# A change to a kernel

A Trainium2 kernel in raw Bass. Each change is traced through the code before it is run; then its result is given, and at the end why.

## The inputs

From the reference program:

~~~python
kernel_name = 'mk_adaln_ffn_d1_seqx_r4_237bf5'
_drawn_inputs = setup_inputs
def setup_inputs(seed: int=0):
    np.random.seed(seed)
    _w = jnp.asarray
    def _rec_inputs():
        import jax
        import jax.numpy as jnp
        _rk = jax.random.key(seed)
        x = -7.109e-05 + 0.9999 * jax.random.normal(jax.random.fold_in(_rk, 1), (128, 64, 1024), jnp.float32)
        _lenS = 64 - jax.random.randint(jax.random.fold_in(_rk, 7), (128,), 0, max(1, 64 // 4) + 1, jnp.int32)
        _lenS2 = 64 - jax.random.randint(jax.random.fold_in(_rk, 8), (128,), 0, max(1, 64 // 4) + 1, jnp.int32)
        itok_B_0_15 = jax.random.randint(jax.random.fold_in(_rk, 11), (128,), 0, 16, jnp.int32)
        return (x, itok_B_0_15)
    x, itok_B_0_15 = _rec_inputs()
    def _L0_cond_setup():
        import jax, jax.numpy as jnp
        import numpy as np
        B, C, T = (64, 64, 1024)
        S, D = (16, 64)
        key = jax.random.key(seed)
        k1, k2, k3 = jax.random.split(key, 3)
        x = jax.random.normal(k1, (B, C, T), dtype=jnp.float32)
        condition = jax.random.randint(k2, (B,), 0, S, dtype=jnp.int64)
        bound = float(np.sqrt(6.0 / C))
        weights = jax.random.uniform(k3, (S, C, D), dtype=jnp.float32, minval=-bound, maxval=bound)
        return {'x': x, 'condition': condition, 'weights': weights}
    _L0_cond_all = _L0_cond_setup()
    _L0_cond_in = {k: v for k, v in _L0_cond_all.items() if k in ('weights',)}
    del _L0_cond_all
    def _L0_ffn_setup():
        import jax, jax.numpy as jnp
        import numpy as np
        B, S, IN, OUT = (4, 512, 1024, 1024)
        key = jax.random.key(seed)
        k_x, k_w, k_s, k_b = jax.random.split(key, 4)
        x = jax.random.normal(k_x, (B, S, IN), dtype=jnp.float16)
        w_q = jax.random.randint(k_w, (IN, OUT), -128, 128, dtype=jnp.int32).astype(jnp.int8)
        scale = (jax.random.uniform(k_s, (OUT,), dtype=jnp.float32) * 0.02 + 0.001).astype(jnp.float16)
        bias = jax.random.normal(k_b, (OUT,), dtype=jnp.float16)
        return {'x': x, 'w_q': w_q, 'scale': scale, 'bias': bias}
    _L0_ffn_all = _L0_ffn_setup()
    _L0_ffn_in = {k: v for k, v in _L0_ffn_all.items() if k in ('w_q', 'scale', 'bias')}
    del _L0_ffn_all
    return {'x': x, 'itok_B_0_15': itok_B_0_15, 'L0_cond_weights': _L0_cond_in['weights'], 'L0_ffn_w_q': _L0_ffn_in['w_q'], 'L0_ffn_scale': _L0_ffn_in['scale'], 'L0_ffn_bias': _L0_ffn_in['bias']}
def setup_inputs(seed=0):
    import zlib
    import numpy as np
    out = dict(_drawn_inputs(seed))
    spreads = {}
    factors = {}
    for name, (base, spread) in spreads.items():
        noise = np.random.default_rng([zlib.crc32(name.encode()), seed]).standard_normal(out[name].shape)
        drawn = base * np.exp(spread * noise) if base else spread * noise
        out[name] = jnp.asarray(drawn.astype(out[name].dtype))
    for name, factor in factors.items():
        out[name] = (out[name] * factor).astype(out[name].dtype)
    return out
~~~

## The kernel

This version passes the check below.

~~~python
import concourse.bass as bass
from concourse import mybir
from contextlib import ExitStack
def cond_ffn_residual(
    nc: bass.Bass,
    x: bass.AP,
    cond: bass.AP,
    cond_w: bass.AP,
    w_q_words: bass.AP,
    scale: bass.AP,
    bias: bass.AP,
    out: bass.AP,
):
    fp32 = mybir.dt.float32
    fp32r = mybir.dt.float32r
    fp16 = mybir.dt.float16
    int8 = mybir.dt.int8
    int32 = mybir.dt.int32
    ALU = mybir.AluOpType
    ACT = mybir.ActivationFunctionType
    P = 128
    Q = 32
    NQ = P // Q
    B, C, T = x.shape
    _, S, D = cond_w.shape
    O = bias.shape[0]
    BP = P // C
    PAIRS = B // BP
    KT = T // P
    TQ = T // NQ
    NH = 512
    HALVES = O // NH
    SLOTS = 4
    ROUNDS = PAIRS // SLOTS
    TWO = 2
    GP = HALVES * BP
    DMA = 16
    WARM = (5, 16)
    S3_LATE = 4
    WQ_BLOCKS = [(0, 2), (2, 4), (4, KT)]
    WQ_BLOCK_OF = [n for n, (lo, hi) in enumerate(WQ_BLOCKS) for _ in range(lo, hi)]
    GROUPS = [0, 2, 1, 3]
    LAST = PAIRS - 1
    END_PIECES = [slice(0, NH), slice(NH, NH + NH // 2), slice(NH + NH // 2, O)]
    EARLY = 5
    KH = KT // 2
    x_pairs = x.rearrange("(n b) c t -> n (b c) t", b=BP)
    out_pairs = out.rearrange("(n b) d o -> n (b d) o", b=BP)
    wq_tiles = w_q_words.rearrange("(g k t) o -> g t k o", g=NQ, t=Q)
    def rows(b):
        return slice(b * C, (b + 1) * C)
    def cols(h):
        return slice(h * NH, (h + 1) * NH)
    def exists(pair):
        return 0 <= pair < PAIRS if isinstance(pair, int) else True
    def at_least(eng, semaphore, value):
        if not isinstance(value, int) or value > 0:
            eng.wait_ge(semaphore, value)
    ctx = ExitStack()
    with ctx:
        def sb(name, shape, dt):
            return ctx.enter_context(nc.sbuf_tensor(name, shape, dt))
        def pb(name, shape, dt):
            return ctx.enter_context(nc.psum_tensor(name, shape, dt))
        def sem(name):
            return ctx.enter_context(nc.semaphore(name))
        cond_sb = sb("cond_sb", [1, B], int32)
        table = sb("table", [P, S, D], fp32)
        parts = sb("parts", [P, S, 3 * D], fp32r)
        wq_words = sb("wq_words", [P, KT, O // 4], int32)
        wq_sb = wq_words[:, :, :].bitcast(int8)
        w16 = sb("w16", [P, KT, O], fp16)
        w = sb("w", [P, KT, O], fp32r)
        scale_rows = sb("scale_rows", [P, O], fp16)
        one_row = sb("one_row", [P, P], fp16)
        bias_bc = sb("bias_bc", [P, O], fp16)
        table_load = sb("table_load", [P, 1], fp32)
        idle = sb("idle", [P, NH], fp16)
        xq = [sb(f"xq{s}", [P, NQ, TQ], fp32) for s in range(SLOTS)]
        xt = [sb(f"xt{s}", [P, KT, P], fp32) for s in range(TWO)]
        xt_hi = [sb(f"xt_hi{s}", [P, KT, P], fp32r) for s in range(TWO)]
        xt_lo = [sb(f"xt_lo{s}", [P, KT, P], fp32r) for s in range(TWO)]
        gg = [[sb(f"gg{s}_{b}", [P, O], fp32r) for b in range(BP)] for s in range(TWO)]
        cw = [[sb(f"cw{s}_{b}", [P, 2 * D], fp32r) for b in range(BP)] for s in range(TWO)]
        low = sb("low", [P, O], fp32)
        both = [sb(f"both{s}", [P, O], fp32) for s in range(TWO)]
        res = [sb(f"res{s}", [P, O], fp32) for s in range(SLOTS)]
        end_w = [sb(f"end_w_{n}", [P, P], fp32r) for n in ("hi", "lo")]
        end_g = [sb(f"end_g_{n}", [P, O], fp32r) for n in ("hi", "lo")]
        g_ps = [[pb(f"g_ps{s}_{h}", [P, NH], fp32) for h in range(HALVES)] for s in range(TWO)]
        o_ps = [pb(f"o_ps{b}", [P, O], fp32) for b in range(BP)]
        end_ps = g_ps[(LAST - 1) % TWO]
        s_cond = sem("cond_loaded")
        s_table = sem("table_loaded")
        s_scale = sem("scale_loaded")
        s_scale_zero = sem("scale_rows_zeroed")
        s_one = sem("one_row_ready")
        s_scale_ps = sem("scale_spread")
        s_bias = sem("bias_loaded")
        s_wq = [sem(f"wq_loaded{n}") for n in range(len(WQ_BLOCKS))]
        s_w16 = sem("w16_ready")
        s_w = sem("w_ready")
        s_idle = sem("idle_zeroed")
        s_thi = sem("table_high_ready")
        s_tlo = sem("table_low_ready")
        s_xq = [sem(f"xq_loaded{s}") for s in range(SLOTS)]
        s_x = [sem(f"x_loaded{s}") for s in range(SLOTS)]
        s_first = [{n: sem(f"pair{p}_first_half_{n}") for n in ("xt", "xt_hi", "xt_lo")} for p in range(TWO)]
        s_xt = sem("xt_ready")
        s_xthi = sem("xt_hi_ready")
        s_xtlo = sem("xt_lo_ready")
        s_g = sem("g_half_done")
        s_ghi = sem("g_hi_ready")
        s_glo = sem("g_lo_ready")
        s_cw = sem("cw_ready")
        s_o = sem("o_batch_done")
        s_low = sem("low_ready")
        s_both = sem("both_ready")
        s_xb = sem("x_plus_bias_ready")
        s_res = sem("result_ready")
        s_end_zero = sem("end_w_zeroed")
        s_end_w = sem("end_w_ready")
        s_end_hi = sem("end_g_hi_ready")
        s_end_lo = sem("end_g_lo_ready")
        s_end_o = sem("end_half_done")
        s_end_res = sem("end_piece_ready")
        s_last_out = sem("last_pair_half_stored")
        s_out = [sem(f"out_stored{s}") for s in range(SLOTS)]
        block = ctx.enter_context(nc.Block())
        def rounds(eng, period, extra):
            def one(r):
                for s in range(SLOTS):
                    period(r * SLOTS + s, s, r)
            one(0)
            with eng.Fori(1, ROUNDS - 1) as r:
                one(r)
            one(ROUNDS - 1)
            for s in range(extra):
                period(PAIRS + s, s, ROUNDS)
        @block.sync
        def _(sp):
            def pair_of(ap, pair):
                return ap[pair, :, :] if isinstance(pair, int) else (
                    ap[bass.ds(pair, 1), :, :].rearrange("a p t -> (a p) t"))
            def load_group(pair, s, g):
                sp.dma_start(xq[s][g * Q:(g + 1) * Q, :, :],
                             pair_of(x_pairs, pair)[:, g * TQ:(g + 1) * TQ].rearrange("(q c) t -> c q t", q=NQ)
                             ).then_inc(s_xq[s], DMA)
            def load_quarters(pair, s):
                for g in GROUPS:
                    load_group(pair, s, g)
            def load_x(pair, s):
                sp.dma_start(res[s][:, :], pair_of(x_pairs, pair)).then_inc(s_x[s], DMA)
            def load_wq(n, g):
                lo, hi = WQ_BLOCKS[n]
                sp.dma_start(wq_words[g * Q:(g + 1) * Q, lo:hi, :], wq_tiles[g, :, lo:hi, :]).then_inc(s_wq[n], DMA)
            sp.dma_start(scale_rows[0:Q, :], scale.rearrange("(a o) -> a o", a=1).to_broadcast([Q, O])
                         ).then_inc(s_scale, DMA)
            for n in range(TWO):
                for g in (2, 3):
                    load_wq(n, g)
                for g in (2, 3):
                    load_group(n, n, g)
            for g in GROUPS:
                load_wq(2, g)
            for b in range(BP):
                sp.dma_start(table[rows(b), :, :], cond_w).then_inc(s_table, DMA)
            sp.dma_start(cond_sb[:, :], cond.rearrange("(a b) -> a b", a=1)).then_inc(s_cond, DMA)
            load_quarters(2, 2)
            load_quarters(3, 3)
            sp.dma_start(bias_bc[:, :], bias.rearrange("(a o) -> a o", a=1).to_broadcast([P, O])
                         ).then_inc(s_bias, DMA)
            load_x(0, 0)
            def period(pair, s, r):
                if exists(pair + SLOTS):
                    sp.wait_ge(s_xt, pair + 1)
                    load_quarters(pair + SLOTS, s)
                if exists(pair + 1):
                    t = (s + 1) % SLOTS
                    at_least(sp, s_out[t], DMA * (r + (s + 1) // SLOTS))
                    load_x(pair + 1, t)
                if isinstance(pair, int) and pair - 2 >= LAST - 1:
                    if pair - 2 == LAST - 1:
                        for h in range(HALVES):
                            sp.wait_ge(s_res, LAST + h)
                            sp.dma_start(out_pairs[LAST - 1, :, cols(h)], res[(LAST - 1) % SLOTS][:, cols(h)]
                                         ).then_inc(s_last_out, DMA)
                    else:
                        for n, c in enumerate(END_PIECES):
                            sp.wait_ge(s_end_res, n + 1)
                            sp.dma_start(out_pairs[LAST, :, c], res[LAST % SLOTS][:, c]).then_inc(s_last_out, DMA)
                elif exists(pair - 2):
                    t = (s - 2) % SLOTS
                    sp.wait_ge(s_res, pair - 1)
                    sp.dma_start(pair_of(out_pairs, pair - 2), res[t][:, :]).then_inc(s_out[t], DMA)
            rounds(sp, period, 2)
            for s in range(SLOTS):
                sp.wait_ge(s_out[s], DMA * (ROUNDS - (s >= (LAST - 1) % SLOTS)))
            sp.wait_ge(s_last_out, DMA * (HALVES + len(END_PIECES)))
        @block.gpsimd
        def _(pool):
            def take_low(pair, two):
                pool.wait_ge(s_xt, pair + 1)
                pool.wait_ge(s_xthi, pair + 1)
                nc.gpsimd.tensor_tensor(xt_lo[two][:, :, :], xt[two][:, :, :], xt_hi[two][:, :, :].bitcast(fp32),
                                        ALU.subtract).then_inc(s_xtlo, 1)
            def add_both(pair, t, two, c):
                pool.wait_ge(s_xb, pair + 1)
                pool.wait_ge(s_both, BP * (pair + 1))
                nc.gpsimd.tensor_tensor(res[t][:, c], res[t][:, c], both[two][:, c], ALU.add).then_inc(s_res, 1)
            def add_bias(s, r):
                pool.wait_ge(s_x[s], DMA * (r + 1))
                nc.gpsimd.tensor_tensor(res[s][:, :], res[s][:, :], bias_bc[:, :], ALU.add).then_inc(s_xb, 1)
            def first_low(pair, ks):
                if ks.start >= KH:
                    pool.wait_ge(s_xthi, pair + 1)
                else:
                    pool.wait_ge(s_first[pair]["xt_hi"], 1)
                if pair == 0 and ks.start < KH:
                    pool.wait_ge(s_first[0]["xt"], 1)
                else:
                    pool.wait_ge(s_xt, pair + 1)
                nc.gpsimd.tensor_tensor(xt_lo[pair][:, ks, :], xt[pair][:, ks, :], xt_hi[pair][:, ks, :].bitcast(fp32),
                                        ALU.subtract).then_inc(s_xtlo if ks.start >= KH else s_first[pair]["xt_lo"], 1)
            for n in range(2):
                nc.gpsimd.memset(end_w[n][:, :].bitcast(fp32), 0.0).then_inc(s_end_zero, 1)
            first_low(0, slice(0, 2))
            first_low(0, slice(2, KH))
            first_low(0, slice(KH, KT))
            first_low(1, slice(0, 2))
            first_low(1, slice(2, KH))
            first_low(1, slice(KH, KT))
            pool.wait_ge(s_g, HALVES)
            take_low(2, 0)
            pool.wait_ge(s_bias, DMA)
            add_bias(0, 0)
            add_bias(1, 0)
            pool.wait_ge(s_g, HALVES * 2)
            take_low(3, 1)
            add_both(0, 0, 0, slice(0, O))
            add_bias(2, 0)
            pool.wait_ge(s_g, HALVES * 3)
            take_low(4, 0)
            add_both(1, 1, 1, slice(0, O))
            add_bias(3, 0)
            def period(pair, s, r):
                if isinstance(pair, int) and pair < SLOTS:
                    return
                if isinstance(pair, int) and pair - 2 >= LAST - 1:
                    if pair - 2 == LAST - 1:
                        for h in range(HALVES):
                            pool.wait_ge(s_xb, LAST)
                            pool.wait_ge(s_both, BP * (LAST - 1) + BP * (h + 1))
                            nc.gpsimd.tensor_tensor(res[(LAST - 1) % SLOTS][:, cols(h)],
                                                    res[(LAST - 1) % SLOTS][:, cols(h)],
                                                    both[(LAST - 1) % TWO][:, cols(h)], ALU.add).then_inc(s_res, 1)
                    return
                if exists(pair - 2):
                    add_both(pair - 2, (s - 2) % SLOTS, s % TWO, slice(0, O))
                if exists(pair + 1):
                    pool.wait_ge(s_g, HALVES * pair)
                    take_low(pair + 1, (s + 1) % TWO)
                if exists(pair):
                    add_bias(s, r)
            rounds(pool, period, 2)
        @block.scalar
        def _(act):
            def take_high(pair, two):
                act.wait_ge(s_xt, pair + 1)
                nc.scalar.activation(xt_hi[two][:, :, :], xt[two][:, :, :], ACT.Copy).then_inc(s_xthi, 1)
            def pick(pair, two):
                for b in range(BP):
                    c = act.value_load(cond_sb[0:1, bass.ds(pair * BP + b, 1)], min_val=0, max_val=S - 1)
                    nc.scalar.activation(cw[two][b][:, :],
                                         parts[:, bass.ds(c, 1), b * D:(b + 2) * D].bitcast(fp32)
                                         .rearrange("p a d -> p (a d)"), ACT.Copy).then_inc(s_cw, 1)
            def g_high(pair, two, h):
                act.wait_ge(s_g, HALVES * pair + h + 1)
                for b in range(BP):
                    nc.scalar.activation(gg[two][b][rows(b), cols(h)], g_ps[two][h][rows(b), :], ACT.Copy
                                         ).then_inc(s_ghi, 1)
            def widen(k):
                act.wait_ge(s_w16, k + 1)
                nc.scalar.activation(w[:, k, :], w16[:, k, :], ACT.Copy).then_inc(s_w, 1)
            def first_high(pair, h):
                ks = slice(h * KH, (h + 1) * KH)
                if pair == 0 and h == 0:
                    act.wait_ge(s_first[0]["xt"], 1)
                else:
                    act.wait_ge(s_xt, pair + 1)
                nc.scalar.activation(xt_hi[pair][:, ks, :], xt[pair][:, ks, :], ACT.Copy
                                     ).then_inc(s_xthi if h else s_first[pair]["xt_hi"], 1)
            def table_high(at):
                nc.scalar.activation(parts[:, :, at:at + D], table[:, :, :], ACT.Copy).then_inc(s_thi, 1)
            def take_down(pair):
                for b in range(BP):
                    act.wait_ge(s_o, BP * pair + b + 1)
                    at_least(act, s_both, BP * (pair - 1) + b + 1)
                    nc.scalar.activation(low[rows(b), :], o_ps[b][rows(1 - b), :], ACT.Copy).then_inc(s_low, 1)
            for n in range(TWO):
                lo, hi = WQ_BLOCKS[n]
                for g in (0, 1):
                    act.dma_start(wq_words[g * Q:(g + 1) * Q, lo:hi, :], wq_tiles[g, :, lo:hi, :]
                                  ).then_inc(s_wq[n], DMA)
                for g in (0, 1):
                    act.dma_start(xq[n][g * Q:(g + 1) * Q, :, :],
                                  x_pairs[n, :, g * TQ:(g + 1) * TQ].rearrange("(q c) t -> c q t", q=NQ)
                                  ).then_inc(s_xq[n], DMA)
            act.wait_ge(s_idle, 1)
            nc.scalar.activation(table_load[:, :], idle[:, 0:1], ACT.Copy)
            widen(0)
            widen(1)
            first_high(0, 0)
            first_high(0, 1)
            widen(2)
            first_high(1, 0)
            widen(3)
            first_high(1, 1)
            for k in range(KH, KT):
                widen(k)
            act.wait_ge(s_table, BP * DMA)
            table_high(0)
            table_high(2 * D)
            act.wait_ge(s_g, HALVES)
            take_high(2, 0)
            for h in range(HALVES):
                g_high(0, 0, h)
            act.wait_ge(s_thi, 2)
            act.wait_ge(s_tlo, 1)
            act.wait_ge(s_cond, DMA)
            pick(0, 0)
            for h in range(HALVES):
                g_high(1, 1, h)
            pick(1, 1)
            take_down(0)
            take_high(3, 1)
            g_high(2, 0, 0)
            pick(2, 0)
            take_down(1)
            g_high(2, 0, 1)
            def end_high(h):
                act.wait_ge(s_g, HALVES * LAST + h + 1)
                nc.scalar.activation(end_g[0][:, cols(h)], g_ps[LAST % TWO][h][:, :], ACT.Copy).then_inc(s_end_hi, 1)
            def end_pick():
                act.wait_ge(s_end_zero, 2)
                for b in range(BP):
                    c = act.value_load(cond_sb[0:1, LAST * BP + b:LAST * BP + b + 1], min_val=0, max_val=S - 1)
                    for n in range(2):
                        nc.scalar.activation(end_w[n][rows(b), rows(b)],
                                             parts[rows(b), bass.ds(c, 1), n * D:(n + 1) * D].bitcast(fp32)
                                             .rearrange("p a d -> p (a d)"), ACT.Copy).then_inc(s_end_w, 1)
            def end_turn():
                for h in range(HALVES):
                    for b in range(BP):
                        act.wait_ge(s_o, BP * (LAST - 1) + b + 1)
                        act.wait_ge(s_both, BP * (LAST - 1))
                        nc.scalar.activation(low[rows(b), cols(h)], o_ps[b][rows(1 - b), cols(h)], ACT.Copy
                                             ).then_inc(s_low, 1)
                end_high(0)
            def period(pair, s, r):
                if isinstance(pair, int) and pair >= LAST:
                    if pair == LAST:
                        g_high(LAST - 1, (LAST - 1) % TWO, 1)
                        end_pick()
                        end_turn()
                    else:
                        end_high(1)
                    return
                if isinstance(pair, int) and pair < 3:
                    return
                if exists(pair - 1) and not (isinstance(pair, int) and pair == 3):
                    g_high(pair - 1, (s - 1) % TWO, 1)
                if exists(pair + 1):
                    act.wait_ge(s_g, HALVES * pair)
                    take_high(pair + 1, (s + 1) % TWO)
                if exists(pair):
                    act.wait_ge(s_o, BP * (pair - 1))
                    g_high(pair, s % TWO, 0)
                    pick(pair, s % TWO)
                if exists(pair - 1):
                    take_down(pair - 1)
            rounds(act, period, 1)
        @block.vector
        def _(dve):
            nc.vector.memset(idle[:, :], 0.0).then_inc(s_idle, 1)
            nc.vector.memset(scale_rows[Q:2 * Q, :], 0.0).then_inc(s_scale_zero, 1)
            nc.vector.memset(scale_rows[2 * Q:P, :], 0.0).then_inc(s_scale_zero, 1)
            nc.vector.memset(one_row[:, :], 0.0).then_inc(s_one, 1)
            dve.wait_ge(s_one, 1)
            nc.vector.memset(one_row[0:1, :], 1.0).then_inc(s_one, 1)
            def transpose(pair, s, r, two):
                dve.wait_ge(s_xq[s], DMA * NQ * (r + 1))
                nc.vector.transpose(xt[two][:, :, :].rearrange("p j (q c) -> p q j c", c=Q),
                                    xq[s][:, :, :].rearrange("p q (j t) -> p q j t", t=Q)).then_inc(s_xt, 1)
            def g_low(pair, two, h):
                for b in range(BP):
                    dve.wait_ge(s_ghi, GP * pair + BP * h + b + 1)
                    nc.vector.tensor_tensor(gg[two][b][rows(1 - b), cols(h)], g_ps[two][h][rows(b), :],
                                            gg[two][b][rows(b), cols(h)].bitcast(fp32), ALU.subtract
                                            ).then_inc(s_glo, 1)
            def first_turn(h):
                dve.wait_ge(s_xq[0], DMA * NQ)
                nc.vector.transpose(
                    xt[0][:, h * KH:(h + 1) * KH, :].rearrange("p j (q c) -> p q j c", c=Q),
                    xq[0][:, :, h * KH * Q:(h + 1) * KH * Q].rearrange("p q (j t) -> p q j t", t=Q)
                ).then_inc(s_xt if h else s_first[0]["xt"], 1)
            def scale_w(k):
                if k == 0:
                    dve.wait_ge(s_scale_ps, HALVES)
                dve.wait_ge(s_wq[WQ_BLOCK_OF[k]], DMA * NQ)
                nc.vector.tensor_tensor(w16[:, k, :], wq_sb[:, k, :], o_ps[1][:, :], ALU.mult).then_inc(s_w16, 1)
            def add_up(pair, two):
                at_least(dve, s_res, pair - 1)
                for b in range(BP):
                    dve.wait_ge(s_o, BP * pair + b + 1)
                    dve.wait_ge(s_low, BP * pair + b + 1)
                    nc.vector.tensor_tensor(both[two][rows(b), :], o_ps[b][rows(b), :], low[rows(b), :], ALU.add
                                            ).then_inc(s_both, 1)
            scale_w(0)
            scale_w(1)
            first_turn(0)
            first_turn(1)
            scale_w(2)
            transpose(1, 1, 0, 1)
            for k in range(3, KT):
                scale_w(k)
            dve.wait_ge(s_xtlo, 1)
            transpose(2, 2, 0, 0)
            dve.wait_ge(s_table, BP * DMA)
            dve.wait_ge(s_thi, 1)
            nc.vector.tensor_tensor(parts[:, :, D:2 * D], table[:, :, :], parts[:, :, 0:D].bitcast(fp32),
                                    ALU.subtract).then_inc(s_tlo, 1)
            dve.wait_ge(s_xtlo, 2)
            transpose(3, 3, 0, 1)
            for pair in range(TWO):
                for h in range(HALVES):
                    g_low(pair, pair, h)
            add_up(0, 0)
            dve.wait_ge(s_xtlo, 3)
            transpose(4, 0, 1, 0)
            g_low(2, 0, 0)
            add_up(1, 1)
            g_low(2, 0, 1)
            def end_low(h):
                dve.wait_ge(s_end_hi, h + 1)
                nc.vector.tensor_tensor(end_g[1][:, cols(h)], g_ps[LAST % TWO][h][:, :],
                                        end_g[0][:, cols(h)].bitcast(fp32), ALU.subtract).then_inc(s_end_lo, 1)
            def end_sum(h, c):
                end = res[LAST % SLOTS]
                dve.wait_ge(s_xb, PAIRS)
                dve.wait_ge(s_end_o, h + 1)
                nc.vector.tensor_tensor(end[:, c], end_ps[h][:, c.start - h * NH:c.stop - h * NH], end[:, c], ALU.add
                                        ).then_inc(s_end_res, 1)
            def end_turn():
                dve.wait_ge(s_res, LAST - 2)
                for h in range(HALVES):
                    for b in range(BP):
                        dve.wait_ge(s_o, BP * (LAST - 1) + b + 1)
                        dve.wait_ge(s_low, BP * (LAST - 1) + BP * h + b + 1)
                        nc.vector.tensor_tensor(both[(LAST - 1) % TWO][rows(b), cols(h)], o_ps[b][rows(b), cols(h)],
                                                low[rows(b), cols(h)], ALU.add).then_inc(s_both, 1)
                end_low(0)
            def period(pair, s, r):
                if isinstance(pair, int) and pair >= LAST:
                    if pair == LAST:
                        g_low(LAST - 1, (LAST - 1) % TWO, 1)
                        end_turn()
                    else:
                        end_low(1)
                        for c in END_PIECES:
                            end_sum(c.start // NH, c)
                    return
                if isinstance(pair, int) and pair < 3:
                    return
                if exists(pair - 1) and not (isinstance(pair, int) and pair == 3):
                    g_low(pair - 1, (s - 1) % TWO, 1)
                if exists(pair + 2):
                    dve.wait_ge(s_xtlo, pair + 1)
                    transpose(pair + 2, (s + 2) % SLOTS, r + (s + 2) // SLOTS, s % TWO)
                if exists(pair):
                    g_low(pair, s % TWO, 0)
                if exists(pair - 1):
                    add_up(pair - 1, (s - 1) % TWO)
            rounds(dve, period, 1)
        @block.tensor
        def _(pe):
            def product(two, h, k):
                for part in (xt_hi, xt_lo):
                    last = nc.tensor.matmul(g_ps[two][h][:, :], part[two][:, k, :], w[:, k, cols(h)],
                                            start=(k == 0 and part is xt_hi),
                                            stop=(k == KT - 1 and part is xt_lo))
                if k == KT - 1:
                    last.then_inc(s_g, 1)
            def stage2(two, h, ks=range(KT)):
                for k in ks:
                    product(two, h, k)
            def keep_warm(count):
                for _ in range(count):
                    nc.tensor.matmul(o_ps[0][:, cols(0)], idle[:, 0:P], idle[:, :], start=True, stop=True)
            def first_part(pair, part, k):
                for h in range(HALVES):
                    nc.tensor.matmul(g_ps[pair][h][:, :], part[pair][:, k, :], w[:, k, cols(h)],
                                     start=(k == 0 and part is xt_hi), stop=False)
            def first_blocks(pair, k):
                pe.wait_ge(s_w, k + 1)
                for h in range(HALVES):
                    product(pair, h, k)
            def spread_scale():
                pe.wait_ge(s_scale, DMA)
                pe.wait_ge(s_scale_zero, 2)
                pe.wait_ge(s_one, 2)
                for h in range(HALVES):
                    nc.tensor.matmul(o_ps[1][:, cols(h)], one_row[:, :], scale_rows[:, cols(h)], start=True, stop=True
                                     ).then_inc(s_scale_ps, 1)
            def opening():
                keep_warm(WARM[0])
                spread_scale()
                keep_warm(WARM[1])
                pe.wait_ge(s_first[0]["xt_hi"], 1)
                for k in range(2):
                    pe.wait_ge(s_w, k + 1)
                    first_part(0, xt_hi, k)
                pe.wait_ge(s_first[0]["xt_lo"], 1)
                for k in range(2):
                    first_part(0, xt_lo, k)
                pe.wait_ge(s_first[0]["xt_lo"], 2)
                first_blocks(0, 2)
                pe.wait_ge(s_first[1]["xt_hi"], 1)
                for k in range(2):
                    first_part(1, xt_hi, k)
                pe.wait_ge(s_first[1]["xt_lo"], 1)
                for k in range(2):
                    first_part(1, xt_lo, k)
                pe.wait_ge(s_first[1]["xt_lo"], 2)
                first_blocks(1, 2)
                first_blocks(0, 3)
                first_blocks(1, 3)
                for pair in range(TWO):
                    pe.wait_ge(s_xthi, pair + 1)
                    pe.wait_ge(s_xtlo, pair + 1)
                    for k in range(KH, KT):
                        first_blocks(pair, k)
            def stage3_half(two, b, h):
                return nc.tensor.matmul(o_ps[b][:, cols(h)], cw[two][b][:, :], gg[two][b][:, cols(h)],
                                        start=True, stop=True)
            def stage3(pair, two):
                pe.wait_ge(s_ghi, GP * (pair + 1))
                pe.wait_ge(s_glo, GP * (pair + 1))
                pe.wait_ge(s_cw, BP * (pair + 1))
                at_least(pe, s_both, BP * pair)
                for b in range(BP):
                    for h in range(HALVES):
                        last = stage3_half(two, b, h)
                    last.then_inc(s_o, 1)
            pe.wait_ge(s_idle, 1)
            def period(pair, s, r):
                if isinstance(pair, int) and pair == 0:
                    opening()
                    return
                if isinstance(pair, int) and pair == 1:
                    return
                if isinstance(pair, int) and pair - 1 == LAST:
                    pe.wait_ge(s_end_w, 2 * BP)
                    for h in range(HALVES):
                        for part, ready in ((0, s_end_hi), (1, s_end_lo)):
                            pe.wait_ge(ready, h + 1)
                            for n in range(2):
                                last = nc.tensor.matmul(end_ps[h][:, :], end_w[n][:, :], end_g[part][:, cols(h)],
                                                        start=(part == 0 and n == 0), stop=(part == 1 and n == 1))
                        last.then_inc(s_end_o, 1)
                    return
                pe.wait_ge(s_xthi, pair + 1)
                pe.wait_ge(s_xtlo, pair + 1)
                if isinstance(pair, int) and pair == 2:
                    pe.wait_ge(s_ghi, BP)
                    pe.wait_ge(s_glo, BP)
                    stage2(0, 0, range(KH))
                    stage3(0, 0)
                    stage2(0, 0, range(KH, KT))
                    stage2(0, 1)
                    stage3(1, 1)
                    return
                if isinstance(pair, int) and pair == 3:
                    stage2(1, 0)
                    stage2(1, 1, range(S3_LATE))
                    stage3(2, 0)
                    stage2(1, 1, range(S3_LATE, KT))
                    return
                if isinstance(pair, int) and pair == LAST:
                    stage2(LAST % TWO, 0, range(EARLY))
                    stage3(LAST - 1, (LAST - 1) % TWO)
                    stage2(LAST % TWO, 0, range(EARLY, KT))
                    stage2(LAST % TWO, 1)
                    return
                stage2(s % TWO, 0)
                stage3(pair - 1, (s - 1) % TWO)
                stage2(s % TWO, 1)
            rounds(pe, period, 1)
_INS = ['x', 'itok_B_0_15', 'L0_cond_weights', 'L0_ffn_w_q', 'L0_ffn_scale', 'L0_ffn_bias']
_OUTS = [((128, 64, 1024), 'float32')]
def kernel(**inputs):
    import numpy as _np
    import concourse.bacc as _bacc
    from concourse import mybir as _mybir
    from concourse.bass_utils import run_bass_kernel_spmd as _run
    nc = _bacc.Bacc("TRN2", target_bir_lowering=False, num_devices=1)
    arrays, args = {}, []
    for name in _INS:
        a = _np.ascontiguousarray(inputs[name])
        if a.dtype == _np.int8:
            a = a.view(_np.int32)
        if name == 'L0_cond_weights':
            a = _np.ascontiguousarray(a.transpose(1, 0, 2))
        arrays[f"in_{name}_dram"] = a
        args.append(nc.dram_tensor(f"in_{name}_dram", a.shape, _mybir.dt.from_np(a.dtype), kind="ExternalInput").ap())
    for i, (shape, dtype) in enumerate(_OUTS):
        dt = _mybir.dt.from_np(_np.dtype(dtype))
        args.append(nc.dram_tensor(f"out_{i}_dram", shape, dt, kind="ExternalOutput").ap())
    cond_ffn_residual(nc, *args)
    r = _run(nc, [arrays], core_ids=[0])
    got = tuple(r.results[0][f"out_{i}_dram"] for i in range(len(_OUTS)))
    return got[0]
~~~

## The check

Each version is built for the chip and then run in the instruction-level simulator with its race detector on. The run must end, and the outputs must be finite and agree with the reference within bounds. A version can fail by a data race, a semaphore race, a deadlock, NaN or inf, wrong values, a read of memory that it has not written, or a refusal by the build. The simulator fills memory that was never written with NaN and refuses most reads of bytes that still belong to an earlier tile.

## Change 1, to the kernel above

~~~diff
--- before.py
+++ after.py
@@ -16,6 +16,7 @@
     fp16 = mybir.dt.float16
     int8 = mybir.dt.int8
     int32 = mybir.dt.int32
+    bf16 = mybir.dt.bfloat16
     ALU = mybir.AluOpType
     ACT = mybir.ActivationFunctionType
     P = 128
@@ -42,7 +43,11 @@
     GROUPS = [0, 2, 1, 3]
     LAST = PAIRS - 1
     END_PIECES = [slice(0, NH), slice(NH, NH + NH // 2), slice(NH + NH // 2, O)]
-    EARLY = 5
+    END_S3 = 4
+    F16 = 2 * 4
+    ONE = 2.0 ** -25
+    SUM_RANGE = (2.0 ** -100, 2.0 ** 102)
+    EXPONENT = 0x7F000000
     KH = KT // 2
     x_pairs = x.rearrange("(n b) c t -> n (b c) t", b=BP)
     out_pairs = out.rearrange("(n b) d o -> n (b d) o", b=BP)
@@ -53,6 +58,10 @@
         return slice(h * NH, (h + 1) * NH)
     def exists(pair):
         return 0 <= pair < PAIRS if isinstance(pair, int) else True
+    def scaled(pair):
+        return exists(pair) and (pair >= F16 if isinstance(pair, int) else True)
+    def later_third(pair):
+        return scaled(pair + 1) and exists(pair + 2)
     def at_least(eng, semaphore, value):
         if not isinstance(value, int) or value > 0:
             eng.wait_ge(semaphore, value)
@@ -83,6 +92,13 @@
         gg = [[sb(f"gg{s}_{b}", [P, O], fp32r) for b in range(BP)] for s in range(TWO)]
         cw = [[sb(f"cw{s}_{b}", [P, 2 * D], fp32r) for b in range(BP)] for s in range(TWO)]
         low = sb("low", [P, O], fp32)
+        lo16 = [sb(f"lo16_{s}", [P, KT, P], fp16) for s in range(TWO)]
+        ones = sb("ones", [P, P], bf16)
+        size = sb("size", [P, O], bf16)
+        sums = [sb(f"sums{s}", [P, 1], bf16) for s in range(SLOTS)]
+        clamped = sb("clamped", [P, 1], fp32)
+        factor = [sb(f"factor{s}", [P, 1], fp32) for s in range(SLOTS)]
+        inverse = [sb(f"inverse{s}", [P, 1], fp32) for s in range(SLOTS)]
         both = [sb(f"both{s}", [P, O], fp32) for s in range(TWO)]
         res = [sb(f"res{s}", [P, O], fp32) for s in range(SLOTS)]
         end_w = [sb(f"end_w_{n}", [P, P], fp32r) for n in ("hi", "lo")]
@@ -117,6 +133,12 @@
         s_low = sem("low_ready")
         s_both = sem("both_ready")
         s_xb = sem("x_plus_bias_ready")
+        s_ones = sem("ones_ready")
+        s_size = sem("size_summed")
+        s_sum = sem("size_spread")
+        s_clamped = sem("size_read")
+        s_factor = sem("factor_ready")
+        s_xs = sem("x_scaled")
         s_res = sem("result_ready")
         s_end_zero = sem("end_w_zeroed")
         s_end_w = sem("end_w_ready")
@@ -131,8 +153,9 @@
             def one(r):
                 for s in range(SLOTS):
                     period(r * SLOTS + s, s, r)
-            one(0)
-            with eng.Fori(1, ROUNDS - 1) as r:
+            for r in range(F16 // SLOTS):
+                one(r)
+            with eng.Fori(F16 // SLOTS, ROUNDS - 1) as r:
                 one(r)
             one(ROUNDS - 1)
             for s in range(extra):
@@ -204,6 +227,11 @@
                 pool.wait_ge(s_xthi, pair + 1)
                 nc.gpsimd.tensor_tensor(xt_lo[two][:, :, :], xt[two][:, :, :], xt_hi[two][:, :, :].bitcast(fp32),
                                         ALU.subtract).then_inc(s_xtlo, 1)
+            def take_low16(pair, two):
+                pool.wait_ge(s_xt, pair + 1)
+                pool.wait_ge(s_xthi, pair + 1)
+                nc.gpsimd.tensor_tensor(lo16[two][:, :, :], xt[two][:, :, :], xt_hi[two][:, :, :].bitcast(fp32),
+                                        ALU.subtract).then_inc(s_xtlo, 1)
             def add_both(pair, t, two, c):
                 pool.wait_ge(s_xb, pair + 1)
                 pool.wait_ge(s_both, BP * (pair + 1))
@@ -232,6 +260,7 @@
             first_low(1, slice(KH, KT))
             pool.wait_ge(s_g, HALVES)
             take_low(2, 0)
+            nc.gpsimd.memset(ones[:, :], ONE).then_inc(s_ones, 1)
             pool.wait_ge(s_bias, DMA)
             add_bias(0, 0)
             add_bias(1, 0)
@@ -255,19 +284,40 @@
                                                     res[(LAST - 1) % SLOTS][:, cols(h)],
                                                     both[(LAST - 1) % TWO][:, cols(h)], ALU.add).then_inc(s_res, 1)
                     return
-                if exists(pair - 2):
+                if later_third(pair):
+                    add_bias(s, r)
+                    pool.wait_ge(s_g, HALVES * pair)
+                    take_low16(pair + 1, (s + 1) % TWO)
                     add_both(pair - 2, (s - 2) % SLOTS, s % TWO, slice(0, O))
+                    return
+                add_both(pair - 2, (s - 2) % SLOTS, s % TWO, slice(0, O))
                 if exists(pair + 1):
                     pool.wait_ge(s_g, HALVES * pair)
-                    take_low(pair + 1, (s + 1) % TWO)
-                if exists(pair):
-                    add_bias(s, r)
+                    if scaled(pair + 1):
+                        take_low16(pair + 1, (s + 1) % TWO)
+                    else:
+                        take_low(pair + 1, (s + 1) % TWO)
+                add_bias(s, r)
             rounds(pool, period, 2)
         @block.scalar
         def _(act):
             def take_high(pair, two):
                 act.wait_ge(s_xt, pair + 1)
                 nc.scalar.activation(xt_hi[two][:, :, :], xt[two][:, :, :], ACT.Copy).then_inc(s_xthi, 1)
+            def pick_scaled(pair, s):
+                act.wait_ge(s_factor, TWO * (pair - F16 + 1))
+                for b in range(BP):
+                    c = act.value_load(cond_sb[0:1, bass.ds(pair * BP + b, 1)], min_val=0, max_val=S - 1)
+                    nc.scalar.activation(cw[s % TWO][b][:, :],
+                                         parts[:, bass.ds(c, 1), b * D:(b + 2) * D].bitcast(fp32)
+                                         .rearrange("p a d -> p (a d)"), ACT.Copy, scale=inverse[s][:, 0:1]
+                                         ).then_inc(s_cw, 1)
+            def sum_size(pair, s, r):
+                at_least(act, s_size, pair - F16)
+                act.wait_ge(s_xq[s], DMA * NQ * (r + 1))
+                with nc.allow_low_precision(reason="only the exponent of the sum is used, with room above it"):
+                    nc.scalar.activation(size[:, :], xq[s][:, :, :].rearrange("p q t -> p (q t)"), ACT.Abs,
+                                         accum_out=sums[s][:, 0:1]).then_inc(s_size, 1)
             def pick(pair, two):
                 for b in range(BP):
                     c = act.value_load(cond_sb[0:1, bass.ds(pair * BP + b, 1)], min_val=0, max_val=S - 1)
@@ -343,24 +393,27 @@
                 nc.scalar.activation(end_g[0][:, cols(h)], g_ps[LAST % TWO][h][:, :], ACT.Copy).then_inc(s_end_hi, 1)
             def end_pick():
                 act.wait_ge(s_end_zero, 2)
+                act.wait_ge(s_factor, TWO * (LAST - F16 + 1))
                 for b in range(BP):
                     c = act.value_load(cond_sb[0:1, LAST * BP + b:LAST * BP + b + 1], min_val=0, max_val=S - 1)
                     for n in range(2):
                         nc.scalar.activation(end_w[n][rows(b), rows(b)],
                                              parts[rows(b), bass.ds(c, 1), n * D:(n + 1) * D].bitcast(fp32)
-                                             .rearrange("p a d -> p (a d)"), ACT.Copy).then_inc(s_end_w, 1)
+                                             .rearrange("p a d -> p (a d)"), ACT.Copy,
+                                             scale=inverse[LAST % SLOTS][rows(b), 0:1]).then_inc(s_end_w, 1)
             def end_turn():
+                end_high(0)
                 for h in range(HALVES):
                     for b in range(BP):
                         act.wait_ge(s_o, BP * (LAST - 1) + b + 1)
                         act.wait_ge(s_both, BP * (LAST - 1))
                         nc.scalar.activation(low[rows(b), cols(h)], o_ps[b][rows(1 - b), cols(h)], ACT.Copy
                                              ).then_inc(s_low, 1)
-                end_high(0)
             def period(pair, s, r):
                 if isinstance(pair, int) and pair >= LAST:
                     if pair == LAST:
                         g_high(LAST - 1, (LAST - 1) % TWO, 1)
+                        take_down(LAST - 2)
                         end_pick()
                         end_turn()
                     else:
@@ -370,15 +423,20 @@
                     return
                 if exists(pair - 1) and not (isinstance(pair, int) and pair == 3):
                     g_high(pair - 1, (s - 1) % TWO, 1)
-                if exists(pair + 1):
-                    act.wait_ge(s_g, HALVES * pair)
-                    take_high(pair + 1, (s + 1) % TWO)
-                if exists(pair):
-                    act.wait_ge(s_o, BP * (pair - 1))
+                act.wait_ge(s_g, HALVES * pair)
+                take_high(pair + 1, (s + 1) % TWO)
+                act.wait_ge(s_o, BP * (pair - 1))
+                if scaled(pair):
+                    if scaled(pair - 1):
+                        take_down(pair - 2)
+                    g_high(pair, s % TWO, 0)
+                    pick_scaled(pair, s)
+                else:
                     g_high(pair, s % TWO, 0)
                     pick(pair, s % TWO)
-                if exists(pair - 1):
                     take_down(pair - 1)
+                if scaled(pair + 4):
+                    sum_size(pair + 4, s, r + 1)
             rounds(act, period, 1)
         @block.vector
         def _(dve):
@@ -388,8 +446,24 @@
             nc.vector.memset(one_row[:, :], 0.0).then_inc(s_one, 1)
             dve.wait_ge(s_one, 1)
             nc.vector.memset(one_row[0:1, :], 1.0).then_inc(s_one, 1)
+            def find_factor(pair, s, bank):
+                dve.wait_ge(s_sum, pair - F16 + 1)
+                nc.vector.tensor_scalar(clamped[:, 0:1], bank[:, 0:1], SUM_RANGE[0], SUM_RANGE[1], ALU.max, ALU.min
+                                        ).then_inc(s_clamped, 1)
+                dve.wait_ge(s_clamped, pair - F16 + 1)
+                nc.vector.tensor_scalar(inverse[s][:, 0:1].bitcast(int32), clamped[:, 0:1].bitcast(int32),
+                                        EXPONENT, None, ALU.bitwise_and).then_inc(s_factor, 1)
+                nc.vector.tensor_scalar(factor[s][:, 0:1].bitcast(int32), clamped[:, 0:1].bitcast(int32),
+                                        EXPONENT, EXPONENT, ALU.bitwise_and, ALU.bitwise_xor).then_inc(s_factor, 1)
+            def scale_x(pair, s):
+                dve.wait_ge(s_factor, TWO * (pair - F16 + 1))
+                nc.vector.tensor_scalar(xq[s][:, :, :], xq[s][:, :, :], factor[s][:, 0:1], None, ALU.mult
+                                        ).then_inc(s_xs, 1)
             def transpose(pair, s, r, two):
                 dve.wait_ge(s_xq[s], DMA * NQ * (r + 1))
+                if scaled(pair):
+                    scale_x(pair, s)
+                    dve.wait_ge(s_xs, pair - F16 + 1)
                 nc.vector.transpose(xt[two][:, :, :].rearrange("p j (q c) -> p q j c", c=Q),
                                     xq[s][:, :, :].rearrange("p q (j t) -> p q j t", t=Q)).then_inc(s_xt, 1)
             def g_low(pair, two, h):
@@ -452,6 +526,7 @@
                 nc.vector.tensor_tensor(end[:, c], end_ps[h][:, c.start - h * NH:c.stop - h * NH], end[:, c], ALU.add
                                         ).then_inc(s_end_res, 1)
             def end_turn():
+                end_low(0)
                 dve.wait_ge(s_res, LAST - 2)
                 for h in range(HALVES):
                     for b in range(BP):
@@ -459,11 +534,11 @@
                         dve.wait_ge(s_low, BP * (LAST - 1) + BP * h + b + 1)
                         nc.vector.tensor_tensor(both[(LAST - 1) % TWO][rows(b), cols(h)], o_ps[b][rows(b), cols(h)],
                                                 low[rows(b), cols(h)], ALU.add).then_inc(s_both, 1)
-                end_low(0)
             def period(pair, s, r):
                 if isinstance(pair, int) and pair >= LAST:
                     if pair == LAST:
                         g_low(LAST - 1, (LAST - 1) % TWO, 1)
+                        add_up(LAST - 2, LAST % TWO)
                         end_turn()
                     else:
                         end_low(1)
@@ -477,10 +552,15 @@
                 if exists(pair + 2):
                     dve.wait_ge(s_xtlo, pair + 1)
                     transpose(pair + 2, (s + 2) % SLOTS, r + (s + 2) // SLOTS, s % TWO)
-                if exists(pair):
+                if scaled(pair):
+                    if scaled(pair - 1):
+                        add_up(pair - 2, s % TWO)
                     g_low(pair, s % TWO, 0)
-                if exists(pair - 1):
+                else:
+                    g_low(pair, s % TWO, 0)
                     add_up(pair - 1, (s - 1) % TWO)
+                if scaled(pair + 3):
+                    find_factor(pair + 3, (s + 3) % SLOTS, g_ps[(s + 1) % TWO][1])
             rounds(dve, period, 1)
         @block.tensor
         def _(pe):
@@ -494,6 +574,24 @@
             def stage2(two, h, ks=range(KT)):
                 for k in ks:
                     product(two, h, k)
+            def high(two, h, first):
+                for k in range(KT):
+                    last = nc.tensor.matmul(g_ps[two][h][:, :], xt_hi[two][:, k, :], w[:, k, cols(h)],
+                                            start=(first and k == 0), stop=(not first and k == KT - 1))
+                if not first:
+                    last.then_inc(s_g, 1)
+            def low16(two, h, first, ks=range(KT)):
+                for k in ks:
+                    last = nc.tensor.matmul(g_ps[two][h][:, :], lo16[two][:, k, :], w16[:, k, cols(h)],
+                                            start=(first and k == 0), stop=(not first and k == KT - 1))
+                if not first and KT - 1 in ks:
+                    last.then_inc(s_g, 1)
+            def split_done(pair):
+                pe.wait_ge(s_ghi, GP * (pair + 1))
+                pe.wait_ge(s_glo, GP * (pair + 1))
+            def spread_size(pair, s, bank):
+                pe.wait_ge(s_size, pair - F16 + 1)
+                nc.tensor.matmul(bank[:, 0:1], ones[:, :], sums[s][:, 0:1], start=True, stop=True).then_inc(s_sum, 1)
             def keep_warm(count):
                 for _ in range(count):
                     nc.tensor.matmul(o_ps[0][:, cols(0)], idle[:, 0:P], idle[:, :], start=True, stop=True)
@@ -544,8 +642,7 @@
                 return nc.tensor.matmul(o_ps[b][:, cols(h)], cw[two][b][:, :], gg[two][b][:, cols(h)],
                                         start=True, stop=True)
             def stage3(pair, two):
-                pe.wait_ge(s_ghi, GP * (pair + 1))
-                pe.wait_ge(s_glo, GP * (pair + 1))
+                split_done(pair)
                 pe.wait_ge(s_cw, BP * (pair + 1))
                 at_least(pe, s_both, BP * pair)
                 for b in range(BP):
@@ -586,14 +683,33 @@
                     stage3(2, 0)
                     stage2(1, 1, range(S3_LATE, KT))
                     return
-                if isinstance(pair, int) and pair == LAST:
-                    stage2(LAST % TWO, 0, range(EARLY))
-                    stage3(LAST - 1, (LAST - 1) % TWO)
-                    stage2(LAST % TWO, 0, range(EARLY, KT))
-                    stage2(LAST % TWO, 1)
+                if scaled(pair):
+                    two = s % TWO
+                    high(two, 0, True)
+                    low16(two, 0, False)
+                    if exists(pair + 3):
+                        split_done(pair - 1)
+                        spread_size(pair + 3, (s + 3) % SLOTS, g_ps[(s + 1) % TWO][1])
+                    pe.wait_ge(s_clamped, pair - F16 + 3 if exists(pair + 2) else PAIRS - F16)
+                    if isinstance(pair, int) and pair == LAST:
+                        low16(two, 1, True, range(END_S3))
+                        stage3(LAST - 1, (LAST - 1) % TWO)
+                        low16(two, 1, True, range(END_S3, KT))
+                        high(two, 1, False)
+                        return
+                    low16(two, 1, True)
+                    high(two, 1, False)
+                    stage3(pair - 1, (s - 1) % TWO)
                     return
                 stage2(s % TWO, 0)
+                if scaled(pair + 3):
+                    if pair + 3 == F16:
+                        pe.wait_ge(s_ones, 1)
+                    split_done(pair - 1)
+                    spread_size(pair + 3, (s + 3) % SLOTS, g_ps[(s + 1) % TWO][1])
                 stage3(pair - 1, (s - 1) % TWO)
+                if scaled(pair + 2):
+                    pe.wait_ge(s_clamped, pair - F16 + 3)
                 stage2(s % TWO, 1)
             rounds(pe, period, 1)
 _INS = ['x', 'itok_B_0_15', 'L0_cond_weights', 'L0_ffn_w_q', 'L0_ffn_scale', 'L0_ffn_bias']
~~~

### Trace

1. Hunks, in order.
   - Constants: `bf16`, `F16 = 8`, `END_S3`, `ONE`, `SUM_RANGE`, `EXPONENT`; `EARLY` is removed. Helpers `scaled` and `later_third`.
   - SBUF: `lo16`, `ones`, `size`, `sums`, `clamped`, `factor`, `inverse`. Semaphores `s_ones`, `s_size`, `s_sum`, `s_clamped`, `s_factor`, `s_xs`.
   - `rounds`: r = 0, 1 unrolled, Fori over 2..14, then 15.
   - Pool: `take_low16`, memset of `ones`, `add_bias` moved first in later periods.
   - ACT: `pick_scaled`, `sum_size`, scaled `end_pick`, `take_down(pair - 2)`, `end_high(0)` moved earlier.
   - DVE: `find_factor`, `scale_x`, later `add_up`, `end_low(0)` moved earlier.
   - PE: `high`, `low16`, `split_done`, `spread_size` into column 0 of `g_ps[(s+1)%2][1]`, and `stage3` after both halves.

2. Sizes. B=128, BP=2, so PAIRS=64, ROUNDS=16 and LAST=63. New SBUF bytes per partition are 4096 + 256 + 2048 and a few small columns, about 6.4 KB on roughly 177 KB, below the usable 208 KiB. PSUM gains no tensor; the eight banks stay g_ps (4) and o_ps (4).

3. Operand legality. `bank[:, 0:1]` is the only PSUM input of its VectorE instruction. The `spread_size` matmul has bf16 operands [128,128] and [128,1] and an fp32 PSUM output. `lo16` and `w16` are both fp16. Pool touches only SBUF. `scale=inverse[s][:, 0:1]` is a per-partition pointer, which ACTIVATE takes. `accum_out` in bf16 sits under `allow_low_precision`. In `end_pick` the output, `parts` and `inverse` all use `rows(b)`.

4. Factor arithmetic. Is factor × inverse equal to 1? The mask 0x7F000000 keeps the top seven exponent bits: biased exponent e (even), mantissa 0. The xor gives 254−e, so the values are 2^(e−127) and 2^(127−e). The Trainium skill says bit-vector mode passes raw bits and a raw immediate; the mask is also exact in fp32. For this data the sum of |x| is about 105000, times 2^-25 about 0.0031, so e=118, factor 2^9, inverse 2^-9. Scaled x peaks near 2600, so its low part fits fp16. `w` is a widening of `w16`, so both products use the same weights. Closed.

5. First writes. `sum_size(8)` runs in ACT period 4 with `s_xq[0] >= 16*4*3 = 192`, the third load of slot 0, which is pair 8. `spread_size(8)` is in PE period 5 after `s_ones` and `s_size >= 1`. `find_factor(8)` is in DVE period 5 and waits `s_sum >= 1`. `transpose(8)` in DVE period 6 waits `s_factor >= 2`, scales, then waits `s_xs >= 1`. `take_low16(8)` is in Pool period 7. `pick_scaled(8)` waits `s_factor >= 2`. Every new buffer is written before it is read.

6. Does the borrowed PSUM column collide? PE period p calls `split_done(p-1)` (s_ghi and s_glo at 4p), so all reads of `g_ps[(s+1)%2][1]` for pair p−1 are finished before the spread. The next writer of that bank is half 1 of pair p+1, which waits `s_clamped >= (p+1)-8+3 = p-4`. Clamp number p+3−8+1 = p−4 is pair p+3's. Exact. At p=6 the wait is 1 and at p=7 it is 2. The last spread is at p=60; periods 61 to 63 wait 56 = PAIRS−F16. The bank's next `start=True` clears the bits. Closed.

7. Half 0 of pair p overwrites pair p−2's bank. `stage3(p-2)` in PE period p−1 calls `split_done(p-2)`. Closed. `s_g` gets one increment per half: half 0 by `low16(..., False)`, half 1 by `high(..., False)`. For LAST, the two `low16(two, 1, True, ...)` calls add none and only k=0 starts.

8. Slot reuse.
   - `xt_hi` and `lo16` of pair p−1 are overwritten after `s_g >= 2p`. Half 1 now ends with `high`, after its `low16`; matmuls complete in program order. Closed.
   - `sums[s]`: `sum_size(p+4)` follows `s_g >= 2p`, past the spread of pair p in PE period p−3.
   - `size`: self wait `s_size >= pair-8`.
   - `clamped`: `find_factor(p+3)` follows `scale_x(p+2)` in the same DVE period, which waited for all earlier factor increments.
   - `xq[s]`: the reload waits `s_xt`, whose chain includes s_size, s_sum, s_factor and s_xs.
   - `inverse`: `find_factor(p+3)` rewrites pair p−1's slot. Its reader `pick_scaled(p-1)` precedes `sum_size(p+3)` on ACT, whose `s_size` leads to `s_sum`. The skill names ACT's queue strict FIFO; `g_high(p,0)`, also after the picks, is waited on by `g_low(p,0)` just before. Issue order alone is not completion, so this is the thinnest ordering, but it rests on completion of two later ACT instructions.

9. Deadlock, a middle period p=20. PE: half 0 needs `s_xthi, s_xtlo >= 21`, from ACT and Pool period 19. `split_done(19)` needs ACT and DVE step one of period 20, after their period 19. DVE 19 ends with `find_factor(22)`, fed by PE 19's spread, before PE 19's later waits. `s_size >= 16` comes from `sum_size(23)` at the end of ACT 19, needing sync period 19's loads. Those need the store of pair 16 (sync 18), whose `add_both(16)` is in Pool 18. No cycle.

10. PE 20's `stage3(19)` needs `s_both >= 38`, `add_up(18)` in DVE 20. That follows `transpose(22)` (factor from DVE 19) and needs `take_down(18)` in ACT 20. ACT 20 first needs `s_g >= 40`, `s_xt >= 22` and `s_o >= 38`, all from period 19. Clear. `add_up(18)` waits `s_res >= 17`, `add_both(16)` in Pool 18, so `both[0]` is free.

11. Transition. ACT and DVE do pair 6 in period 7 and skip it at 8, since `scaled(7)` is false; pair 7 follows in period 9. PE 8 needs `s_both >= 14`, given by `add_up(6)`. In PE 5 to 7 the spread precedes `stage3`, while the clamp wait follows it, so `find_factor` after `add_up` does not block.

12. End. ACT and DVE 62 handle pair 60; period 63 handles pair 61 with `take_down(61)` and `add_up(61)`. PE 63's `stage3(62)` waits `s_both >= 124`, which is exactly pair 61. Does the moved `end_high(0)` block it? It waits `s_g >= 127`, given by half 0, issued before `stage3(62)`; `end_low(0)` follows it. Both come after pair 61's take-down and add-up. DVE then waits `s_res >= 61`, `add_both(60)` in Pool 62. Pool 62 takes the other branch, still producing `take_low16(63)` and `add_bias(62)`. Pool 63 does `add_both(61)` and `add_bias(63)`, so `s_xb` reaches 64. `end_w` waits `s_factor >= 112`. Final `end_ps` is `g_ps[0]`, drained by `split_done(62)`.

13. Weighing. No count disagrees and no cycle appears. The riskiest new access is the spread into the live g bank, closed by `split_done(pair - 1)` and `s_clamped`; next are the `inverse` reuse of step 8 and the builder's acceptance of the new operand forms. The forecast is a pass.

Verdict before the run: it passes the check (chance of passing: 82 in 100).

### Result

The version failed with a data race.

~~~text
RaceCondition: Single-core race (core 0)
WRITE(low) without proper synchronization with prior op READ(low) which is DVE instruction #76, but this WRITE is only synchronized with DVE instructions through #73.
Prior Instruction I-1697 : DVE TensorTensor wait:S[low_ready]>=13 out=[dt.float32@both0_set:[[1024, 64], [1, 1024]]] in=[dt.float32@o_ps0_set:[[1024, 64], [1, 1024]], dt.float32@low_set:[[1024, 64], [1, 1024]]] op=AluOpType.add  update:S[both_ready]++1
Current Instruction I-997 : ACT Activation wait:S[both_ready]>=R[Activation_tmp_994] out=[dt.float32@low_set:[[1024, 64], [1, 1024]]] in=[dt.float32@o_ps0_set+65536:[[1024, 64], [1, 1024]], 0, 1, 0] func=ActivationFunctionType.Copy  update:S[low_ready]++1
~~~

## Trying a fix

The message pairs an ACT write of `low` with an earlier DVE read of it that waits `low_ready` >= 13, which is `BP * 6 + 1`: batch 0 of `add_up(6)`. The write waits on a register, so it is in the loop. Change 1 starts `Fori` at `F16 // SLOTS` = 2, so pair 8 is no int there and `scaled(pair - 1)` returns True, against step 11. Period 7 has already run `take_down(6)`; period 8 repeats it, waiting only `s_both` >= 11, which does not cover the first `add_up(6)`. DVE repeats `add_up(6)` by the same test. Every pair must be taken once. Unrolling round 2 makes pair 8 an int, so both engines skip; changing `rounds` mends both branches at one place.

~~~diff
--- before.py
+++ after.py
@@ -154,7 +154,7 @@
                 for s in range(SLOTS):
                     period(r * SLOTS + s, s, r)
-            for r in range(F16 // SLOTS):
+            for r in range(F16 // SLOTS + 1):
                 one(r)
-            with eng.Fori(F16 // SLOTS, ROUNDS - 1) as r:
+            with eng.Fori(F16 // SLOTS + 1, ROUNDS - 1) as r:
                 one(r)
             one(ROUNDS - 1)
~~~

Period 8 now skips and period 9 takes pair 7, so `s_low` and `s_both` gain two per pair again. PE 8 finds `s_both` >= 14 from period 7, and pair 7's write waits 13 and 14, after the reads of pair 6. Rounds 3 to 14 stay in the loop, where every `scaled` test is truly true. The risk is a later fault hidden so far, in the closing periods or the values; the recounted waits there agree, so a pass is likely. Chance of passing: 88 in 100.

The patched version passed the check.

The run bears out the cause: with round 2 unrolled, the data race is gone and no other failure appears, though the patched version was not run on a chip. The patch cures the fault and keeps all of the change's lines of work. It gives up only a shorter program, since one more round is unrolled. `scaled` still answers True for any loop expression, so with the `scaled(pair - 1)` guards as they are, the loop must keep starting at least one round after `F16 // SLOTS`.

## Why change 1 failed

The rule is in the kernel's code. `scaled` ends in `if isinstance(pair, int) else True`, so its threshold is tested only in unrolled periods. Before the change, `take_down(pair - 1)` and `add_up(pair - 1, (s - 1) % TWO)` used the same offset in the loop as in the unrolled periods before it, so each pair was taken once across the seam.

By the code's own counts, a chip can be harmed. The repeat raises `s_low` and `s_both` to 16, so `add_up(7)`, which needs 15, and `stage3(8)`, which needs 16, can start before pair 7's take-down and sum. Not run.

The trace in hindsight. Step 11 went wrong: "ACT and DVE do pair 6 in period 7 and skip it at 8, since `scaled(7)` is false; pair 7 follows in period 9." It evaluated the helper with the integer 7, although step 1 had already recorded the `Fori` over 2..14. The patched version makes that sentence true.

Other steps share the error. Step 10's "`s_both >= 38`, `add_up(18)`" and step 12's "`s_both >= 124`, which is exactly pair 61" do not hold for the failing version: after the repeat the counts run two ahead, so pairs 17 and 60 already meet them. "No count disagrees" in step 13 falls with them. Tallying `s_low` over periods 7 and 8, 14 and then 16 against the 14 that pairs 0 to 6 should give, would have exposed the duplicate. The risks that step 13 ranked first, the borrowed bank and `inverse`, are not what the message reports.

To carry over. When a build-time predicate treats loop expressions as always true, evaluate it as the builder does, once for the whole loop body, compare that answer with the first and last trips, and tally each helper's calls per pair across the seam between unrolled periods and the loop.
